# A change to a kernel

A Trainium2 kernel in raw Bass. Each change is traced through the code before it is run; then its result is given, and at the end why.

## The inputs

From the reference program:

~~~python
kernel_name = 'mk_sandwich_d1_jaxref_r8_6673c6'
_drawn_inputs = setup_inputs
def setup_inputs(seed: int=0):
    np.random.seed(seed)
    _w = jnp.asarray
    def _L0_attn_setup():
        import jax, jax.numpy as jnp
        import numpy as np
        N_FILTERS = 128
        N_HEADS = 16
        key = jax.random.key(seed)
        k1, k2, k3 = jax.random.split(key, 3)
        x = jax.random.normal(k1, (8, 128, N_FILTERS), dtype=jnp.float32)
        w_qkv = jax.random.normal(k2, (N_FILTERS, N_FILTERS * 3), dtype=jnp.float32) * (0.02 / N_FILTERS) ** 0.5
        w_out = jax.random.normal(k3, (N_FILTERS, N_FILTERS), dtype=jnp.float32) * (0.02 / N_FILTERS) ** 0.5
        return {'x': x, 'w_qkv': w_qkv, 'w_out': w_out}
    _L0_attn_in = _L0_attn_setup()
    def _L0_ffn_setup():
        import jax, jax.numpy as jnp
        import numpy as np
        B, S, D = (2, 128, 128)
        E, K, F, FS = (8, 2, 64, 128)
        key = jax.random.key(seed)
        ks = jax.random.split(key, 9)
        s = lambda k, shape, fan: jax.random.normal(k, shape, jnp.float32) * fan ** (-0.5)
        return {'x': jax.random.normal(ks[0], (B, S, D), jnp.float32), 'Wr': s(ks[1], (D, E), D), 'Wg': s(ks[2], (E, D, F), D), 'Wu': s(ks[3], (E, D, F), D), 'Wd': s(ks[4], (E, F, D), F), 'Sg': s(ks[5], (D, FS), D), 'Su': s(ks[6], (D, FS), D), 'Sd': s(ks[7], (FS, D), FS), 'expert_bias': jnp.zeros((E,), jnp.float32)}
    _L0_ffn_in = _L0_ffn_setup()
    _d = {'L0_attn_x': _L0_attn_in['x'], 'L0_attn_w_qkv': _L0_attn_in['w_qkv'], 'L0_attn_w_out': _L0_attn_in['w_out'], 'L0_ffn_Wr': _L0_ffn_in['Wr'], 'L0_ffn_Wg': _L0_ffn_in['Wg'], 'L0_ffn_Wu': _L0_ffn_in['Wu'], 'L0_ffn_Wd': _L0_ffn_in['Wd'], 'L0_ffn_Sg': _L0_ffn_in['Sg'], 'L0_ffn_Su': _L0_ffn_in['Su'], 'L0_ffn_Sd': _L0_ffn_in['Sd'], 'L0_ffn_expert_bias': _L0_ffn_in['expert_bias']}
    _x0 = _d['L0_attn_x']
    _d['L0_attn_x'] = jax.random.normal(jax.random.fold_in(jax.random.key(seed), 1), (16, 256, 128), dtype=_x0.dtype)
    del _x0
    return _d
def setup_inputs(seed=0):
    import zlib
    import numpy as np
    out = dict(_drawn_inputs(seed))
    spreads = {'L0_ffn_expert_bias': (0.0, 0.1)}
    factors = {}
    for name, (base, spread) in spreads.items():
        noise = np.random.default_rng([zlib.crc32(name.encode()), seed]).standard_normal(out[name].shape)
        drawn = base * np.exp(spread * noise) if base else spread * noise
        out[name] = jnp.asarray(drawn.astype(out[name].dtype))
    for name, factor in factors.items():
        out[name] = (out[name] * factor).astype(out[name].dtype)
    return out
~~~

## The kernel

This version passes the check below. Parts that the changes do not touch are left out, as marked.

~~~python
from contextlib import ExitStack
import concourse.bass as bass
from concourse import mybir
F32 = mybir.dt.float32
BF16 = mybir.dt.bfloat16
U32 = mybir.dt.uint32
ALU = mybir.AluOpType
ACT = mybir.ActivationFunctionType
AX = mybir.AxisListType
P = 128
EPS = 1e-5
SLOTS = 16
RING = 3
DMA = 16
PARTS_Q = [(0, 3), (0, 2), (0, 1)]
PARTS_K = [(0, 3), (1, 2), (2, 1)]
ROWS = 48
# ... lines 18 to 44 stand in the diff
    NB, N, D = x.shape
    E, _, F = Wg.shape
    H = 16
    DH = D // H
    TT = N // P
    SCALE = float(D) ** -0.5
    STEPS = NB + LAST_LAG
    LOOP_FROM = LAST_LAG + 1
    LOOP_TO = LOOP_FROM + RING * ((NB - LOOP_FROM) // RING)
    assert D == P and N == 256 and 2 * F == P and E == 8 and H * DH == D and NB >= LOOP_TO
    with ExitStack() as ctx:
        def sb(name, shape, dt=F32):
            return ctx.enter_context(nc.sbuf_tensor(name, shape, dt))
        def psum(name, shape):
            return ctx.enter_context(nc.psum_tensor(name, shape, F32))
        def sem(name):
            return ctx.enter_context(nc.semaphore(name))
        wqkv_sb = sb("wqkv_sb", [P, 3 * D])
        wqk_sb = sb("wqk_sb", [P, 2, P])
        wout_sb = sb("wout_sb", [P, D])
        wr_sb = sb("wr_sb", [P, E])
        wg_sb = sb("wg_sb", [P, CHUNKS, P])
        wu_sb = sb("wu_sb", [P, CHUNKS, P])
        wd_sb = sb("wd_sb", [P, CHUNKS, D])
        bias_sb = sb("bias_sb", [P, TT, E])
        ident = sb("ident", [P, P])
        iota_i = sb("iota_i", [P, E], mybir.dt.int32)
        iota = sb("iota", [P, E])
        mhalf = sb("mhalf", [P, TT])
# ... lines 74 to 86 stand in the diff
        pv_sb = sb("pv_sb", [P, 2, N])
        oc = sb("oc", [P, N])
# ... lines 89 to 91 left out
        st = {L: sb(f"st{L}", [P, TT, 6]) for L in (1, 2, 3, 4)}
        mv = {L: sb(f"mv{L}", [P, TT, 2]) for L in (1, 2, 3, 4)}
# ... lines 94 to 103 stand in the diff
        top_v = sb("top_v", [P, TT, 8])
        top_i = sb("top_i", [P, TT, 8], U32)
# ... lines 106 to 114 left out
        th = sb("th", [P, 2, N])
# ... lines 116 to 118 left out
        s1p = [psum(f"s1p{n}", [P, TT, N]) for n in range(2)]
        s2p = [psum(f"s2p{n}", [P, TT, N]) for n in range(2)]
        pvp = psum("pvp", [P, 512])
        bank_a = psum("bank_a", [P, 512])
        bank_d = [psum(f"bank_d{n}", [P, 512]) for n in range(2)]
        qk_dram = [nc.dram_tensor(f"qk_dram{r}", [6, 2, DH, 8, N], BF16).ap() for r in range(RING)]
# ... lines 125 to 128 left out
        w_load = sem("w_load")
# ... lines 130 to 132 left out
        qk_stacked = sem("qk_stacked")
        max_spilled = sem("max_spilled")
        max_stacked = sem("max_stacked")
        pv_spilled = sem("pv_spilled")
        pv_loaded = sem("pv_loaded")
        rw_spilled = sem("rw_spilled")
        rw_loaded = sem("rw_loaded")
# ... lines 140 to 148 left out
        xT_copied = sem("xT_copied")
        qk_done = sem("qk_done")
        part1_done = sem("part1_done")
        rest1_done = sem("rest1_done")
# ... lines 153 to 155 left out
        v_copied = sem("v_copied")
        s1_done = sem("s1_done")
        max_done = sem("max_done")
        maxT_done = sem("maxT_done")
        max1_done = sem("max1_done")
        max_rest_done = sem("max_rest_done")
# ... lines 162 to 165 left out
        pv_done = sem("pv_done")
        pv_copied = sem("pv_copied")
# ... lines 168 to 173 stand in the diff
        router_done = sem("router_done")
        logits_done = sem("logits_done")
# ... lines 176 to 186 left out
        wT_copied = sem("wT_copied")
        gu_done = sem("gu_done")
        tanh_done = sem("tanh_done")
        ha_done = sem("ha_done")
# ... lines 191 to 196 stand in the diff
        vareps_done = {L: sem(f"vareps{L}_done") for L in (1, 2, 3, 4)}
        rstd_done = {L: sem(f"rstd{L}_done") for L in (1, 2, 3, 4)}
        applied = {L: sem(f"applied{L}") for L in (1, 2, 3, 4)}
        block = ctx.enter_context(nc.Block())
        def count(per, b, k=0):
            if isinstance(b, int):
                return per * min(b, NB) + (k if b < NB else 0) if b >= 0 else 0
            return b * per + k if per != 1 else b + k
        def some(n):
            return not isinstance(n, int) or n > 0
        def steps(eng, slots):
            for i in range(LOOP_FROM):
                slots(i, i % RING)
            with eng.Fori(LOOP_FROM, LOOP_TO - RING + 1, RING) as i:
                for r in range(RING):
                    slots(i + r if r else i, (LOOP_FROM + r) % RING)
            for i in range(LOOP_TO, STEPS):
                slots(i, i % RING)
        def live(b):
            return not isinstance(b, int) or 0 <= b < NB
        def due(i, s, name):
            lag, slot = WHEN[name]
# ... lines 219 to 224 stand in the diff
            def load_weights():
                sp.dma_start(wr_sb[:], Wr).then_inc(w_load, DMA)
                sp.dma_start(wg_sb[:, 4, :], Sg).then_inc(w_load, DMA)
                sp.dma_start(wu_sb[:, 4, :], Su).then_inc(w_load, DMA)
                sp.dma_start(wd_sb[:, 4, :], Sd).then_inc(w_load, DMA)
                for e2 in range(2):
                    es = slice(4 * e2, 4 * e2 + 4)
                    half = slice(F * e2, F * e2 + F)
                    sp.dma_start(wg_sb[:, 0:4, half], Wg[es].rearrange("c d f -> d c f")).then_inc(w_load, DMA)
                    sp.dma_start(wu_sb[:, 0:4, half], Wu[es].rearrange("c d f -> d c f")).then_inc(w_load, DMA)
                    sp.dma_start(wd_sb[half, 0:4, :], Wd[es].rearrange("c f d -> f c d")).then_inc(w_load, DMA)
                for t in range(TT):
                    sp.dma_start(bias_sb[:, t, :], bias.rearrange("(a e) -> a e", a=1).broadcast_to([P, E])).then_inc(w_load, DMA)
                for gj in range(8):
                    for u in range(2):
                        sp.dma_start(wout_sb[16 * gj + 8 * u:16 * gj + 8 * u + 8, :],
                                     w_out[64 * u + 8 * gj:64 * u + 8 * gj + 8, :]).then_inc(w_load, DMA)
            def slots(i, r):
                for s in range(SLOTS):
                    if due(i, s, "load_x"):
                        b = i
                        if some(n_wait := count(TT, b)):
                            sp.wait_ge(applied[1], n_wait)
                        sp.dma_start(x_sb[:], x[b].rearrange("(t p) d -> p t d", p=P)).then_inc(x_load, DMA)
# ... lines 249 to 259 stand in the diff
                        for u in range(2):
# ... lines 261 to 271 stand in the diff
                        sp.wait_ge(max3_done, count(1, b, 1))
                        sp.dma_start(max_dram.rearrange("a h n -> h a n"), mparts[:]).then_inc(max_spilled, DMA)
                    if due(i, s, "max_stack"):
                        b = i - lag("max_stack")
                        sp.wait_ge(max_spilled, count(DMA, b, DMA))
                        q = qs[(r - lag("max_stack")) % RING]
                        for u in range(2):
                            sp.dma_start(q[64 * u + ROWS:64 * u + ROWS_MAX], max_dram[:, 8 * u:8 * u + 8, :]).then_inc(max_stacked, DMA)
                    for g in range(2):
                        if due(i, s, f"pv_spill{g}"):
                            b = i - lag(f"pv_spill{g}")
                            sp.wait_ge(pv_copied, count(2, b, g + 1))
                            sp.dma_start(pv_dram[g], pv_sb[:, g, :]).then_inc(pv_spilled, DMA)
                    if due(i, s, "pv_load"):
                        b = i - lag("pv_load")
                        sp.wait_ge(pv_spilled, count(2 * DMA, b, 2 * DMA))
                        rows = pv_dram.rearrange("g (j k) n -> (g j) k n", k=32)
                        sp.dma_start(oc[:], rows[:, 0:16, :]).then_inc(pv_loaded, DMA)
                        sp.dma_start(den[:], rows[:, 16:32, :]).then_inc(pv_loaded, DMA)
                    if due(i, s, "load_x2"):
                        b = i - lag("load_x2")
                        if some(n_wait := count(1, b)):
                            sp.wait_ge(add2_done, n_wait)
                        sp.dma_start(x_res[:], x[b].rearrange("(t p) d -> p t d", p=P)).then_inc(x_res_load, DMA)
                    if due(i, s, "w_spill"):
                        b = i - lag("w_spill")
                        sp.wait_ge(wT_copied, count(1, b, 1))
                        sp.dma_start(rw_dram, rwT[:]).then_inc(rw_spilled, DMA)
                    if due(i, s, "w_load"):
                        b = i - lag("w_load")
                        sp.wait_ge(rw_spilled, count(DMA, b, DMA))
                        for e2 in range(2):
                            src = rw_dram[4 * e2:4 * e2 + 4].rearrange("(a c) n -> a (c n)", a=1).broadcast_to([F, 4 * N])
                            sp.dma_start(rwb[F * e2:F * e2 + F].rearrange("p c n -> p (c n)"), src).then_inc(rw_loaded, DMA)
                    if due(i, s, "store"):
                        b = i - lag("store")
                        sp.wait_ge(add4_done, count(1, b, 1))
                        sp.dma_start(out[b].rearrange("(t p) d -> p t d", p=P), x4[:]).then_inc(stored, DMA)
            steps(sp, slots)
            sp.wait_ge(stored, DMA * NB)
        @block.tensor
        def _(pe):
            pe.wait_ge(consts, 3)
            pe.wait_ge(wqk_done, 2)
            def s1(b, r, k):
                h = head_of(k)
                row = 64 * (h // 8)
                if k == 0:
                    pe.wait_ge(qk_stacked, count(12 * DMA, b, 12 * DMA))
                    pe.wait_ge(ones_done, 1) if isinstance(b, int) and b == 0 else None
                if some(n_wait := count(H, b, k - 1)):
                    pe.wait_ge(max_done, n_wait)
                for c in range(TT):
                    mm = pe.matmul(s1p[k % 2][:, c, :], qs[r][row:row + ROWS, h % 8, c * P:(c + 1) * P],
                                   ks[r][row:row + ROWS, h % 8, :], start=True, stop=True)
                mm.then_inc(s1_done, 1)
            def s2(b, r, k):
                h = head_of(k)
                row = 64 * (h // 8)
                if k == 0:
                    pe.wait_ge(max_stacked, count(2 * DMA, b, 2 * DMA))
                if some(n_wait := count(H, b, k - 1)):
                    pe.wait_ge(exp_done, n_wait)
                for c in range(TT):
                    mm = pe.matmul(s2p[k % 2][:, c, :], ks[r][row:row + ROWS_MAX, h % 8, c * P:(c + 1) * P],
                                   qs[r][row:row + ROWS_MAX, h % 8, :], start=True, stop=True)
                mm.then_inc(s2_done, 1)
            def pv(b, r, g, n):
                u, c = n // TT, n % TT
                if n == 0:
                    pe.wait_ge(exp_done, count(H, b, 8 * g + 8))
                    pe.wait_ge(v_copied, count(1, b, 1))
                    if some(n_wait := count(2, b, g)):
                        pe.wait_ge(pv_copied, n_wait)
                for j in range(4):
                    k = 8 * g + 2 * j + u
                    mm = pe.matmul(pvp[32 * j:32 * j + 32, 0:N], va[r][:, c, k, :], pr[:, k, c * N:(c + 1) * N],
                                   start=(n == 0), stop=(n == 3))
                if n == 3:
                    mm.then_inc(pv_done, 1)
            def slots(i, r):
                for s in range(SLOTS):
                    if due(i, s, "maxT"):
# ... lines 355 to 395 stand in the diff
                    if due(i, s, "proj"):
                        b = i - lag("proj")
# ... lines 398 to 405 stand in the diff
                        mm.then_inc(proj_done, 1)
# ... lines 407 to 413 stand in the diff
                        mm.then_inc(x3T_done, 1)
# ... lines 415 to 422 stand in the diff
                        mm.then_inc(router_done, 1)
                    for n in range(CHUNKS):
                        if due(i, s, f"gu{n}"):
                            b = i - lag(f"gu{n}")
# ... lines 427 to 444 stand in the diff
                    if due(i, s, "down"):
# ... lines 446 to 452 stand in the diff
                                mm = pe.matmul(bank_d[0][:, c * P:(c + 1) * P], src, wd_sb[:, n, :],
                                               start=(n == 0), stop=(n == CHUNKS - 1))
                        mm.then_inc(down_done, 1)
            steps(pe, slots)
        @block.scalar
# ... lines 458 to 466 stand in the diff
                        nc.scalar.activation(pr[:, k, :], s2p[k % 2][:].rearrange("p c n -> p (c n)"),
                                             ACT.Exp, scale=SCALE).then_inc(exp_done, 1)
                    if due(i, s, "max1"):
                        b = i - lag("max1")
# ... lines 471 to 473 left out
                        nc.scalar.activation(mparts[:, 0, :], bank_a[0:H, 0:N], ACT.Copy, scale=-1.0).then_inc(max1_done, 1)
                    if due(i, s, "max2"):
                        b = i - lag("max2")
                        act.wait_ge(max_rest_done, count(1, b, 1))
                        if some(n_wait := count(DMA, b)):
                            act.wait_ge(max_spilled, n_wait)
# ... lines 480 to 488 stand in the diff
                            act.wait_ge(qk_spilled, n_wait)
                        nc.scalar.copy(parts[:, 0:2, :].rearrange("p a n -> p (a n)"), bank_a[:]).then_inc(part1_done, 1)
                    if due(i, s, "part2"):
# ... lines 492 to 502 stand in the diff
                        cp.then_inc(v_copied, 1)
                    for g in range(2):
                        if due(i, s, f"pv_copy{g}"):
                            b = i - lag(f"pv_copy{g}")
                            act.wait_ge(pv_done, count(2, b, g + 1))
# ... lines 508 to 513 stand in the diff
                        if some(n_wait := count(CHUNKS, b)):
                            act.wait_ge(gu_done, n_wait)
                        nc.scalar.copy(x3T[:], bank_d[1][:, 0:N]).then_inc(x3T_copied, 1)
                    for n in range(CHUNKS):
                        if due(i, s, f"tanh{n}"):
                            b = i - lag(f"tanh{n}")
# ... lines 520 to 526 stand in the diff
                        if some(n_wait := count(1, b)):
                            act.wait_ge(gp2_done, n_wait)
                        nc.scalar.activation(ge[:], gd[:], ACT.Exp).then_inc(gexp_done, 1)
                    if due(i, s, "wT_copy"):
                        b = i - lag("wT_copy")
# ... lines 532 to 534 left out
                        nc.scalar.copy(rwT[:], bank_a[0:E, 0:N]).then_inc(wT_copied, 1)
            steps(act, slots)
        @block.vector
        def _(dve):
            for r in range(RING):
# ... lines 540 to 542 left out
            for r in range(RING):
                nc.vector.memset(va[r][:], 0.0).then_inc(zeroed, 1)
            dve.wait_ge(zeroed, RING)
            for r in range(RING):
                dst = va[r][:].rearrange("p c (x u) k -> p (c x) (u k)", u=2)
# ... lines 548 to 551 left out
            for n in range(2):
                nc.vector.tensor_copy(wqk_sb[:, n, :].rearrange("p (u d x) -> p u d x", u=2, d=DH),
                                      wqkv_sb[:, n * D:(n + 1) * D].rearrange("p (u x d) -> p u d x", u=2, x=8)).then_inc(wqk_done, 1)
            dve.wait_ge(iota_i_done, 1)
            nc.vector.tensor_copy(iota[:], iota_i[:]).then_inc(consts, 1)
            def stats(L, b, tiles):
                if some(n_wait := count(TT, b)):
                    dve.wait_ge(aggr_done[L], n_wait)
                for t in range(TT):
                    nc.vector.bn_stats(st[L][:, t, :], tiles(t)).then_inc(stats_done[L], 1)
            def apply(L, b, dst, tiles):
                dve.wait_ge(rstd_done[L], count(1, b, 1))
# ... lines 564 to 571 stand in the diff
                        b = i - lag("max_rest")
# ... lines 573 to 575 left out
                        nc.vector.scalar_tensor_tensor(out=mrest[:], in0=bank_a[0:H, 0:N], scalar=-1.0, in1=mparts[:, 0, :],
                                                       op0=ALU.mult, op1=ALU.subtract).then_inc(max_rest_done, 1)
                    for L in (1, 2, 3, 4):
                        if due(i, s, f"aggr{L}"):
                            b = i - lag(f"aggr{L}")
# ... lines 581 to 593 stand in the diff
                                nc.vector.bn_aggr(mv[L][:, t, :], st[L][:, t, :]).then_inc(aggr_done[L], 1)
                    if due(i, s, "stats1"):
                        dve.wait_ge(x_load, count(DMA, i, DMA))
                        stats(1, i, lambda t: x_sb[:, t, :])
                    if due(i, s, "apply1"):
                        if some(n_wait := count(1, i)):
                            dve.wait_ge(xT_done, n_wait)
                        apply(1, i, xn, lambda t: x_sb[:, t, :])
                    if due(i, s, "rest1"):
# ... lines 603 to 606 left out
                        nc.vector.tensor_tensor(rest[:], bank_a[:], parts[:, 0:2, :].rearrange("p a n -> p (a n)"),
                                                ALU.subtract).then_inc(rest1_done, 1)
                    if due(i, s, "recip"):
                        b = i - lag("recip")
                        dve.wait_ge(pv_loaded, count(2 * DMA, b, 2 * DMA))
                        if some(n_wait := count(1, b)):
                            dve.wait_ge(norm_done, n_wait)
# ... lines 614 to 626 stand in the diff
                        dve.wait_ge(add2_done, count(1, b, 1))
                        stats(3, b, lambda t: x2b[:, t, :])
                    if due(i, s, "apply3"):
                        b = i - lag("apply3")
                        x2b = x2[(r - lag("apply3")) % RING]
                        if some(n_wait := count(1, b)):
                            dve.wait_ge(x3T_done, n_wait)
                        apply(3, b, x3, lambda t: x2b[:, t, :])
                    if due(i, s, "top"):
                        b = i - lag("top")
# ... lines 637 to 639 left out
                        nc.vector.tensor_tensor(lg[:].rearrange("p t e -> p (t e)"), bank_d[0][:, 0:TT * E],
                                                bias_sb[:].rearrange("p t e -> p (t e)"), ALU.add).then_inc(logits_done, 1)
                        dve.wait_ge(consts, 3)
                        dve.wait_ge(logits_done, count(1, b, 1))
# ... lines 644 to 679 left out
                                                        ALU.is_equal, ALU.mult).then_inc(wa_done, 1)
# ... lines 681 to 687 stand in the diff
                            nc.vector.scalar_tensor_tensor(out=ha[:, n % 2, :], in0=th[:, n % 2, :], scalar=1.0, in1=bank[:, 0:N],
                                                           op0=ALU.add, op1=ALU.mult).then_inc(ha_done, 1)
                            dve.wait_ge(ha_done, count(CHUNKS, b, n + 1))
                            if some(n_wait := count(1, b)):
                                dve.wait_ge(down_done, n_wait)
                            nc.vector.scalar_tensor_tensor(out=hb[:, ORDER[n], :], in0=ha[:, n % 2, :], scalar=0.5, in1=bank[:, N:2 * N],
# ... lines 694 to 706 stand in the diff
            nc.gpsimd.memset(ident[:], 0.0).then_inc(ident_zeroed, 1)
            pool.wait_ge(ident_zeroed, 1)
            nc.gpsimd.affine_select(out=ident[:], in_=ident[:], compare_op=ALU.not_equal, fill=1.0, base=0,
# ... lines 710 to 712 left out
            def rstd(L, b):
# ... lines 714 to 718 left out
                if some(n_wait := count(TT, b)):
                    pool.wait_ge(applied[L], n_wait)
# ... lines 721 to 723 left out
            def slots(i, r):
                for s in range(SLOTS):
# ... lines 726 to 741 left out
                    if due(i, s, "norm"):
                        b = i - lag("norm")
                        pool.wait_ge(recip_done, count(1, b, 1))
                        if some(n_wait := count(1, b)):
                            pool.wait_ge(proj_done, n_wait)
                        nc.gpsimd.tensor_tensor(on[:], oc[:], rden[:], ALU.mult).then_inc(norm_done, 1)
                    if due(i, s, "add2"):
                        b = i - lag("add2")
                        pool.wait_ge(applied[2], count(TT, b, TT))
# ... lines 751 to 753 left out
                        nc.gpsimd.tensor_tensor(flat(x2[(r - lag("add2")) % RING]), flat(y2), flat(x_res), ALU.add).then_inc(add2_done, 1)
# ... lines 755 to 761 left out
                    for n in range(4):
                        if due(i, s, f"hw{n}"):
                            b = i - lag(f"hw{n}")
                            if n == 0:
                                pool.wait_ge(rw_loaded, count(2 * DMA, b, 2 * DMA))
# ... lines 767 to 775 left out
                        nc.gpsimd.tensor_tensor(flat(x4), flat(y4), flat(x2[(r - lag("add4")) % RING]), ALU.add).then_inc(add4_done, 1)
# ... lines 777 to 795 left out
~~~

## The check

Each version is built for the chip and then run in the instruction-level simulator with its race detector on. The run must end, and the outputs must be finite and agree with the reference within bounds. A version can fail by a data race, a semaphore race, a deadlock, NaN or inf, wrong values, a read of memory that it has not written, or a refusal by the build. The simulator fills memory that was never written with NaN and refuses most reads of bytes that still belong to an earlier tile.

## Change 1, to the kernel above

~~~diff
--- before.py
+++ after.py
@@ -18,27 +18,27 @@
 ROWS_MAX = 51
 CHUNKS = 5
 ORDER = [4, 0, 1, 2, 3]
-LAST_LAG = 5
-WHEN = {
-    "load_x": (0, 0), "stats1": (0, 2), "aggr1": (0, 3), "rstd1": (0, 2), "apply1": (0, 3), "xT": (0, 4),
-    "xT_copy": (0, 4), "qk": (0, 5), "part1": (0, 5), "rest1": (0, 6), "part2": (0, 7),
-    "part3": (0, 7), "spill": (0, 8), "stack": (0, 10), "v": (0, 13), "v_copy": (0, 14),
-    "maxT": (2, 1), "max1": (2, 1), "max_rest": (2, 2), "max2": (2, 2), "max3": (2, 3),
-    "max_spill": (2, 4), "max_stack": (2, 6),
-    "pv_copy0": (3, 5), "pv_copy1": (3, 13), "pv_spill0": (3, 6), "pv_spill1": (3, 14),
-    "pv_load": (4, 0), "recip": (4, 2), "norm": (4, 3), "proj": (4, 4), "load_x2": (4, 1),
-    "stats2": (4, 5), "aggr2": (4, 6), "rstd2": (4, 5), "apply2": (4, 6), "add2": (4, 6),
-    "stats3": (4, 7), "aggr3": (4, 8), "rstd3": (4, 7), "apply3": (4, 8), "x3T": (4, 9), "x3T_copy": (4, 9),
-    "router": (4, 11), "top": (4, 11), "gate_exp": (4, 12), "gates": (4, 13), "weights": (4, 13),
-    "wT": (4, 15), "wT_copy": (5, 0), "w_spill": (5, 0), "w_load": (5, 2),
-    "gu0": (4, 10), "gu1": (4, 12), "gu2": (4, 13), "gu3": (4, 14), "gu4": (4, 15),
-    "tanh0": (4, 10), "tanh1": (4, 12), "tanh2": (4, 13), "tanh3": (4, 14), "tanh4": (4, 15),
-    "h0": (4, 11), "h1": (4, 13), "h2": (4, 14), "h3": (4, 15), "h4": (5, 0),
-    "hw0": (5, 3), "hw1": (5, 3), "hw2": (5, 4), "hw3": (5, 4), "down": (5, 7),
-    "stats4": (5, 8), "aggr4": (5, 9), "rstd4": (5, 8), "apply4": (5, 9), "add4": (5, 9), "store": (5, 10),
+AT = {
+    "load_x": 0, "stats1": 2, "aggr1": 3, "rstd1": 3, "apply1": 5, "xT": 6, "xT_copy": 6,
+    "qk": 7, "part1": 8, "rest1": 9, "part2": 10, "part3": 11, "spill": 12, "stack": 20,
+    "v": 26, "v_copy": 27,
+    "s1": 27, "maxT": 44, "max1": 44, "max_rest": 45, "max2": 46, "max3": 47,
+    "max_spill": 48, "max_stack": 50,
+    "s2": 53, "pv0": 61, "pv_copy0": 65, "pv_spill0": 66, "pv1": 69, "pv_copy1": 73,
+    "pv_spill1": 74, "pv_load": 76, "recip": 78, "load_x2": 79, "norm": 80,
+    "proj": 82, "proj_copy": 83, "stats2": 84, "aggr2": 85, "rstd2": 85, "apply2": 87, "add2": 87,
+    "stats3": 89, "aggr3": 90, "rstd3": 90, "apply3": 92, "x3T": 93, "x3T_copy": 94,
+    "router": 95, "top": 96, "gate_exp": 97, "gates": 98, "weights": 99, "wT": 100, "wT_copy": 101,
+    "w_spill": 102, "w_load": 104,
+    "gu0": 95, "gu1": 98, "gu2": 100, "gu3": 101, "gu4": 103,
+    "tanh0": 96, "tanh1": 99, "tanh2": 101, "tanh3": 102, "tanh4": 104,
+    "h0": 97, "h1": 100, "h2": 102, "h3": 103, "h4": 105,
+    "hw0": 106, "hw1": 106, "hw2": 107, "hw3": 107, "down": 109, "down_copy": 110,
+    "stats4": 111, "aggr4": 112, "rstd4": 112, "apply4": 114, "add4": 115, "store": 116,
 }
-S2_SLOT = 8
-PV_WHEN = [[(3, 1), (3, 2), (3, 3), (3, 4)], [(3, 9), (3, 10), (3, 11), (3, 12)]]
+WHEN = {name: divmod(at, SLOTS) for name, at in AT.items()}
+LAST_LAG = max(AT.values()) // SLOTS
+BANK = [1, 1, 0, 1, 0]
 def head_of(k):
     return 8 * (k % 2) + k // 2
 def sandwich(nc, x, w_qkv, w_out, Wr, Wg, Wu, Wd, Sg, Su, Sd, bias, out):
@@ -74,13 +74,13 @@
         eps = sb("eps", [P, TT])
         x_sb = sb("x_sb", [P, TT, D])
         xn = sb("xn", [P, TT, D])
-        xT = sb("xT", [P, N])
+        xT = [sb(f"xT{r}", [P, N]) for r in range(RING)]
         parts = sb("parts", [P, 6, N], BF16)
         rest = sb("rest", [P, 2 * N])
         qs = [sb(f"qs{r}", [P, 8, N], BF16) for r in range(RING)]
         ks = [sb(f"ks{r}", [P, 8, N], BF16) for r in range(RING)]
         va = [sb(f"va{r}", [P, TT, H, 32]) for r in range(RING)]
-        mx = sb("mx", [P, TT, H])
+        mx = [sb(f"mx{r}", [P, TT, H]) for r in range(RING)]
         mparts = sb("mparts", [H, 3, N], BF16)
         mrest = sb("mrest", [H, N])
         pr = sb("pr", [P, H, 2 * N])
@@ -94,10 +94,12 @@
         vareps = {L: sb(f"vareps{L}", [P, TT]) for L in (1, 2, 3, 4)}
         rs = {L: sb(f"rs{L}", [P, TT]) for L in (1, 2, 3, 4)}
         x_res = sb("x_res", [P, TT, D])
+        proj = sb("proj", [P, TT, D])
         y2 = sb("y2", [P, TT, D])
         x2 = [sb(f"x2_{r}", [P, TT, D]) for r in range(RING)]
         x3 = sb("x3", [P, TT, D])
         x3T = sb("x3T", [P, N])
+        down = sb("down", [P, TT, D])
         y4 = sb("y4", [P, TT, D])
         x4 = sb("x4", [P, TT, D])
         lg = sb("lg", [P, TT, E])
@@ -168,6 +170,7 @@
         recip_done = sem("recip_done")
         norm_done = sem("norm_done")
         proj_done = sem("proj_done")
+        proj_copied = sem("proj_copied")
         add2_done = sem("add2_done")
         x3T_done = sem("x3T_done")
         x3T_copied = sem("x3T_copied")
@@ -191,6 +194,7 @@
         h_done = sem("h_done")
         hw_done = sem("hw_done")
         down_done = sem("down_done")
+        down_copied = sem("down_copied")
         add4_done = sem("add4_done")
         stats_done = {L: sem(f"stats{L}_done") for L in (1, 2, 3, 4)}
         aggr_done = {L: sem(f"aggr{L}_done") for L in (1, 2, 3, 4)}
@@ -219,6 +223,11 @@
             return slot == s and live(i - lag)
         def lag(name):
             return WHEN[name][0]
+        def turn(i, s, name, count):
+            for n in range(count):
+                l, slot = divmod(AT[name] + n, SLOTS)
+                if slot == s and live(i - l):
+                    yield l, n
         @block.sync
         def _(sp):
             sp.dma_start(wqkv_sb[:], w_qkv).then_inc(wqkv_load, DMA)
@@ -249,11 +258,12 @@
                         if isinstance(i, int) and i == 0:
                             load_weights()
                     if due(i, s, "spill"):
-                        b = i
+                        b = i - lag("spill")
                         sp.wait_ge(part3_done, count(1, b, 1))
                         sp.dma_start(qk_dram[r].rearrange("a u d x n -> (u d x) a n"), parts[:]).then_inc(qk_spilled, DMA)
                     if due(i, s, "stack"):
-                        b = i
+                        b = i - lag("stack")
+                        rb = (r - lag("stack")) % RING
                         if some(n_wait := count(H, b - 2)):
                             sp.wait_ge(s2_done, n_wait)
                         sp.wait_ge(qk_spilled, count(DMA, b, DMA))
@@ -261,11 +271,11 @@
                             row = 64 * u
                             for n in range(3):
                                 first, copies = PARTS_Q[n]
-                                src = qk_dram[r][2 * first:2 * (first + copies):2, u].rearrange("a d x n -> a d (x n)")
-                                sp.dma_start(qs[r][row:row + 8 * copies], src).then_inc(qk_stacked, DMA)
+                                src = qk_dram[rb][2 * first:2 * (first + copies):2, u].rearrange("a d x n -> a d (x n)")
+                                sp.dma_start(qs[rb][row:row + 8 * copies], src).then_inc(qk_stacked, DMA)
                                 first, copies = PARTS_K[n]
-                                src = qk_dram[r][2 * first + 1:2 * first + 2, u].rearrange("a d x n -> a d (x n)").broadcast_to([copies, DH, 8 * N])
-                                sp.dma_start(ks[r][row:row + 8 * copies], src).then_inc(qk_stacked, DMA)
+                                src = qk_dram[rb][2 * first + 1:2 * first + 2, u].rearrange("a d x n -> a d (x n)").broadcast_to([copies, DH, 8 * N])
+                                sp.dma_start(ks[rb][row:row + 8 * copies], src).then_inc(qk_stacked, DMA)
                                 row += 8 * copies
                     if due(i, s, "max_spill"):
                         b = i - lag("max_spill")
@@ -355,41 +365,45 @@
                         b = i - lag("maxT")
                         pe.wait_ge(max_done, count(H, b, H))
                         pe.wait_ge(v_copied, count(1, b + 1, 1))
-                        if some(n_wait := count(1, b - 3, 1)):
-                            pe.wait_ge(wT_copied, n_wait)
+                        if not live(b + 1) and live(b - 4):
+                            pe.wait_ge(wT_copied, count(1, b - 4, 1))
                         for c in range(TT):
-                            mm = pe.transpose(bank_a[0:H, c * P:(c + 1) * P], mx[:, c, :], ident[:])
+                            mm = pe.transpose(bank_a[0:H, c * P:(c + 1) * P], mx[(r - lag("maxT")) % RING][:, c, :], ident[:])
                         mm.then_inc(maxT_done, 1)
-                    if live(i - 1):
-                        s1(i - 1, (r - 1) % RING, s)
-                    b = i - 2 if s >= S2_SLOT else i - 3
-                    if live(b):
-                        s2(b, (r - (2 if s >= S2_SLOT else 3)) % RING, (s - S2_SLOT) % SLOTS)
+                    for l, k in turn(i, s, "s1", H):
+                        s1(i - l, (r - l) % RING, k)
+                    for l, k in turn(i, s, "s2", H):
+                        s2(i - l, (r - l) % RING, k)
                     for g in range(2):
-                        for n in range(4):
-                            l, slot = PV_WHEN[g][n]
-                            if slot == s and live(i - l):
-                                pv(i - l, (r - l) % RING, g, n)
+                        for l, n in turn(i, s, f"pv{g}", 4):
+                            pv(i - l, (r - l) % RING, g, n)
                     if due(i, s, "xT"):
                         b = i
                         pe.wait_ge(applied[1], count(TT, b, TT))
-                        if some(n_wait := count(1, b - 2, 1)):
-                            pe.wait_ge(max_rest_done, n_wait)
-                        if not live(b - 2):
-                            if some(n_wait := count(1, b - 1, 1)):
-                                pe.wait_ge(v_copied, n_wait)
+                        if live(b - 6):
+                            pe.wait_ge(wT_copied, count(1, b - 6, 1))
+                        elif live(b - 3):
+                            pe.wait_ge(max_rest_done, count(1, b - 3, 1))
+                        elif live(b - 2):
+                            pe.wait_ge(v_copied, count(1, b - 2, 1))
+                        elif live(b - 1):
+                            pe.wait_ge(rest1_done, count(1, b - 1, 1))
                         for c in range(TT):
                             mm = pe.transpose(bank_a[:, c * P:(c + 1) * P], xn[:, c, :], ident[:])
                         mm.then_inc(xT_done, 1)
                     if due(i, s, "qk"):
                         pe.wait_ge(xT_copied, count(1, i, 1))
                         for n in range(2):
-                            mm = pe.matmul(bank_a[:, n * N:(n + 1) * N], wqk_sb[:, n, :], xT[:], start=True, stop=True)
+                            mm = pe.matmul(bank_a[:, n * N:(n + 1) * N], wqk_sb[:, n, :], xT[r][:], start=True, stop=True)
                         mm.then_inc(qk_done, 1)
                     if due(i, s, "v"):
-                        pe.wait_ge(rest1_done, count(1, i, 1))
+                        b = i - lag("v")
+                        x_T = xT[(r - lag("v")) % RING]
+                        pe.wait_ge(rest1_done, count(1, b + 1, 1))
+                        if not live(b + 1) and live(b - 5):
+                            pe.wait_ge(wT_copied, count(1, b - 5, 1))
                         for c in range(TT):
-                            mm = pe.matmul(bank_a[:, c * P:(c + 1) * P], xT[:, c * P:(c + 1) * P],
+                            mm = pe.matmul(bank_a[:, c * P:(c + 1) * P], x_T[:, c * P:(c + 1) * P],
                                            wqkv_sb[:, 2 * D:3 * D].rearrange("p (u x d) -> p x u d", u=2, x=8),
                                            start=True, stop=True)
                         mm.then_inc(v_done, 1)
@@ -398,8 +412,8 @@
                         if isinstance(b, int) and b == 0:
                             pe.wait_ge(w_load, DMA * 28)
                         pe.wait_ge(norm_done, count(1, b, 1))
-                        if some(n_wait := count(CHUNKS, b - 1, 4)):
-                            pe.wait_ge(h_done, n_wait)
+                        if some(n_wait := count(1, b)):
+                            pe.wait_ge(logits_done, n_wait)
                         for c in range(TT):
                             mm = pe.matmul(bank_d[0][:, c * P:(c + 1) * P], on[:, c * P:(c + 1) * P], wout_sb[:],
                                            start=True, stop=True)
@@ -407,7 +421,7 @@
                     if due(i, s, "x3T"):
                         b = i - lag("x3T")
                         pe.wait_ge(applied[3], count(TT, b, TT))
-                        if some(n_wait := count(CHUNKS, b)):
+                        if some(n_wait := count(CHUNKS, b - 1, 4)):
                             pe.wait_ge(h_done, n_wait)
                         for c in range(TT):
                             mm = pe.transpose(bank_d[1][:, c * P:(c + 1) * P], x3[:, c, :], ident[:])
@@ -415,8 +429,8 @@
                     if due(i, s, "router"):
                         b = i - lag("router")
                         pe.wait_ge(x3T_copied, count(1, b, 1))
-                        if some(n_wait := count(TT, b)):
-                            pe.wait_ge(applied[4], n_wait)
+                        if some(n_wait := count(1, b)):
+                            pe.wait_ge(down_copied, n_wait)
                         for c in range(TT):
                             mm = pe.matmul(bank_d[0][:, c * E:(c + 1) * E], x3T[:, c * P:(c + 1) * P], wr_sb[:],
                                            start=True, stop=True)
@@ -427,18 +441,19 @@
                             c = ORDER[n]
                             if n == 0:
                                 pe.wait_ge(x3T_copied, count(1, b, 1))
-                            elif n == 1:
-                                pe.wait_ge(logits_done, count(1, b, 1))
+                            elif n == 2:
+                                pe.wait_ge(proj_copied, count(1, b + 1, 1))
+                                if not live(b + 1):
+                                    pe.wait_ge(logits_done, count(1, b, 1))
                             else:
-                                if some(n_wait := count(CHUNKS, b, n - 1)):
-                                    pe.wait_ge(h_done, n_wait)
-                            bank = bank_d[(n + 1) % 2]
+                                pe.wait_ge(h_done, count(CHUNKS, b, {1: 1, 3: 2, 4: 3}[n]))
+                            bank = bank_d[BANK[n]]
                             pe.matmul(bank[:, 0:N], wg_sb[:, c, :], x3T[:], start=True, stop=True)
                             pe.matmul(bank[:, N:2 * N], wu_sb[:, c, :], x3T[:], start=True, stop=True).then_inc(gu_done, 1)
                     if due(i, s, "wT"):
                         b = i - lag("wT")
                         pe.wait_ge(rw_done, count(1, b, 1))
-                        pe.wait_ge(v_copied, count(1, b + 4, 1))
+                        pe.wait_ge(max_rest_done, count(1, b + 3, 1))
                         for c in range(TT):
                             mm = pe.transpose(bank_a[0:E, c * P:(c + 1) * P], rw[:, c, :], ident[:])
                         mm.then_inc(wT_done, 1)
@@ -446,7 +461,6 @@
                         b = i - lag("down")
                         pe.wait_ge(hw_done, count(4, b, 4))
                         pe.wait_ge(h_done, count(CHUNKS, b, CHUNKS))
-                        pe.wait_ge(applied[2], count(TT, b + 1, TT))
                         for c in range(TT):
                             for n in range(CHUNKS):
                                 src = hw[:, n, c * P:(c + 1) * P] if n < 4 else hb[:, 4, c * P:(c + 1) * P]
@@ -458,9 +472,8 @@
         def _(act):
             def slots(i, r):
                 for s in range(SLOTS):
-                    b = i - 2 if s >= S2_SLOT else i - 3
-                    if live(b):
-                        k = (s - S2_SLOT) % SLOTS
+                    for l, k in turn(i, s, "s2", H):
+                        b = i - l
                         act.wait_ge(s2_done, count(H, b, k + 1))
                         if some(n_wait := count(2, b - 1, k // 8 + 1)):
                             act.wait_ge(pv_done, n_wait)
@@ -480,9 +493,9 @@
                         nc.scalar.copy(mparts[:, 1, :], mrest[:]).then_inc(max2_done, 1)
                     if due(i, s, "xT_copy"):
                         act.wait_ge(xT_done, count(1, i, 1))
-                        if some(n_wait := count(1, i)):
+                        if some(n_wait := count(1, i - 2)):
                             act.wait_ge(v_done, n_wait)
-                        nc.scalar.copy(xT[:], bank_a[:, 0:N]).then_inc(xT_copied, 1)
+                        nc.scalar.copy(xT[r][:], bank_a[:, 0:N]).then_inc(xT_copied, 1)
                     if due(i, s, "part1"):
                         act.wait_ge(qk_done, count(1, i, 1))
                         if some(n_wait := count(DMA, i)):
@@ -492,11 +505,11 @@
                         act.wait_ge(rest1_done, count(1, i, 1))
                         nc.scalar.copy(parts[:, 2:4, :].rearrange("p a n -> p (a n)"), rest[:]).then_inc(part2_done, 1)
                     if due(i, s, "v_copy"):
-                        b = i
+                        b = i - lag("v_copy")
                         act.wait_ge(v_done, count(1, b, 1))
                         if some(n_wait := count(2, b - 2)):
                             act.wait_ge(pv_done, n_wait)
-                        dst = va[r][:].rearrange("p c (x u) k -> p (c x) (u k)", u=2)
+                        dst = va[(r - lag("v_copy")) % RING][:].rearrange("p c (x u) k -> p (c x) (u k)", u=2)
                         for u in range(2):
                             cp = nc.scalar.copy(dst[:, :, 40 * u:40 * u + DH],
                                                 bank_a[:, 0:N].rearrange("p (x u d) -> p x u d", u=2, d=DH)[:, :, u, :])
@@ -508,6 +521,18 @@
                             if some(n_wait := count(2 * DMA, b - 1, DMA * (g + 1))):
                                 act.wait_ge(pv_spilled, n_wait)
                             nc.scalar.copy(pv_sb[:, g, :], pvp[:, 0:N]).then_inc(pv_copied, 1)
+                    if due(i, s, "proj_copy"):
+                        b = i - lag("proj_copy")
+                        act.wait_ge(proj_done, count(1, b, 1))
+                        if some(n_wait := count(TT, b)):
+                            act.wait_ge(applied[2], n_wait)
+                        nc.scalar.copy(proj[:].rearrange("p t d -> p (t d)"), bank_d[0][:, 0:N]).then_inc(proj_copied, 1)
+                    if due(i, s, "down_copy"):
+                        b = i - lag("down_copy")
+                        act.wait_ge(down_done, count(1, b, 1))
+                        if some(n_wait := count(TT, b)):
+                            act.wait_ge(applied[4], n_wait)
+                        nc.scalar.copy(down[:].rearrange("p t d -> p (t d)"), bank_d[0][:, 0:N]).then_inc(down_copied, 1)
                     if due(i, s, "x3T_copy"):
                         b = i - lag("x3T_copy")
                         act.wait_ge(x3T_done, count(1, b, 1))
@@ -520,7 +545,7 @@
                             act.wait_ge(gu_done, count(CHUNKS, b, n + 1))
                             if some(n_wait := count(CHUNKS, b, n - 1)):
                                 act.wait_ge(ha_done, n_wait)
-                            nc.scalar.activation(th[:, n % 2, :], bank_d[(n + 1) % 2][:, 0:N], ACT.Tanh, scale=0.5).then_inc(tanh_done, 1)
+                            nc.scalar.activation(th[:, n % 2, :], bank_d[BANK[n]][:, 0:N], ACT.Tanh, scale=0.5).then_inc(tanh_done, 1)
                     if due(i, s, "gate_exp"):
                         b = i - lag("gate_exp")
                         act.wait_ge(gd_done, count(1, b, 1))
@@ -564,8 +589,6 @@
                 for t in range(TT):
                     nc.vector.tensor_scalar(dst[:, t, :], tiles(t), mv[L][:, t, 0:1], rs[L][:, t:t + 1],
                                             ALU.subtract, ALU.mult).then_inc(applied[L], 1)
-            def half(bank):
-                return lambda t: bank[:, t * P:(t + 1) * P]
             def slots(i, r):
                 for s in range(SLOTS):
                     if due(i, s, "max_rest"):
@@ -581,13 +604,13 @@
                             dve.wait_ge(stats_done[L], count(TT, b, TT))
                             if some(n_wait := count(TT, b)):
                                 dve.wait_ge(applied[L], n_wait)
-                    if live(i - 1):
-                        b = i - 1
-                        dve.wait_ge(s1_done, count(H, b, s + 1))
-                        if s == 0:
-                            if some(n_wait := count(1, b)):
+                    for l, k in turn(i, s, "s1", H):
+                        b = i - l
+                        dve.wait_ge(s1_done, count(H, b, k + 1))
+                        if k == 0:
+                            if some(n_wait := count(1, b - 2)):
                                 dve.wait_ge(maxT_done, n_wait)
-                        nc.vector.tensor_reduce(mx[:, :, head_of(s)], s1p[s % 2][:], AX.X, ALU.max).then_inc(max_done, 1)
+                        nc.vector.tensor_reduce(mx[(r - l) % RING][:, :, head_of(k)], s1p[k % 2][:], AX.X, ALU.max).then_inc(max_done, 1)
                     for L in (1, 2, 3, 4):
                         if due(i, s, f"aggr{L}"):
                             for t in range(TT):
@@ -614,13 +637,13 @@
                         nc.vector.reciprocal(rden[:], den[:]).then_inc(recip_done, 1)
                     if due(i, s, "stats2"):
                         b = i - lag("stats2")
-                        dve.wait_ge(proj_done, count(1, b, 1))
-                        stats(2, b, half(bank_d[0]))
+                        dve.wait_ge(proj_copied, count(1, b, 1))
+                        stats(2, b, lambda t: proj[:, t, :])
                     if due(i, s, "apply2"):
                         b = i - lag("apply2")
                         if some(n_wait := count(1, b)):
                             dve.wait_ge(add2_done, n_wait)
-                        apply(2, b, y2, half(bank_d[0]))
+                        apply(2, b, y2, lambda t: proj[:, t, :])
                     if due(i, s, "stats3"):
                         b = i - lag("stats3")
                         x2b = x2[(r - lag("stats3")) % RING]
@@ -681,7 +704,7 @@
                     for n in range(CHUNKS):
                         if due(i, s, f"h{n}"):
                             b = i - lag(f"h{n}")
-                            bank = bank_d[(n + 1) % 2]
+                            bank = bank_d[BANK[n]]
                             dve.wait_ge(tanh_done, count(CHUNKS, b, n + 1))
                             if some(n_wait := count(CHUNKS, b, n - 1)):
                                 dve.wait_ge(h_done, n_wait)
@@ -694,13 +717,13 @@
                                                            op0=ALU.mult, op1=ALU.mult).then_inc(h_done, 1)
                     if due(i, s, "stats4"):
                         b = i - lag("stats4")
-                        dve.wait_ge(down_done, count(1, b, 1))
-                        stats(4, b, half(bank_d[0]))
+                        dve.wait_ge(down_copied, count(1, b, 1))
+                        stats(4, b, lambda t: down[:, t, :])
                     if due(i, s, "apply4"):
                         b = i - lag("apply4")
                         if some(n_wait := count(1, b)):
                             dve.wait_ge(add4_done, n_wait)
-                        apply(4, b, y4, half(bank_d[0]))
+                        apply(4, b, y4, lambda t: down[:, t, :])
             steps(dve, slots)
         @block.gpsimd
         def _(pool):
~~~

### Trace

1. Hunks, in order.
- Constants: `AT` replaces `WHEN`; `LAST_LAG` = 116//16 = 7; `BANK` = [1,1,0,1,0].
- Buffers: `xT` and `mx` become rings of 3; `proj`, `down` are new SBUF tiles; `proj_copied`, `down_copied` are new semaphores; `turn` is a new helper.
- SP: spill and stack take their lag, and stack uses `rb`.
- PE: new bank_a waits in maxT, xT, v, wT; s1, s2, pv go through `turn`; new bank_d waits in proj, x3T, router, gu; down loses its `applied[2]` wait.
- Act: exp through `turn`, ringed xT, ringed va index, two new copies, tanh by `BANK`.
- DVE: s1 maxima into the `mx` ring, stats and apply 2 and 4 from SBUF, h by `BANK`.

2. Loop bounds. LOOP_FROM = 8, LOOP_TO = 8+3*(8//3) = 14, STEPS = 23, NB = 16. The loop runs i = 8 and 11, then 14 to 22 unroll. Ring index is i%3 in all three parts. A symbolic `live` is True; the largest loop lag is 7, so i-7 >= 1, and xT's b-6 >= 2. The assertion holds.

3. `turn` for s1: 27+k gives lag 1 for k=0..4 and lag 2 for k=5..15. It yields exactly one head per slot, with s1(b,15) at 42 and s1(b+1,0) at 43. s2 covers 53..68 likewise. The parameter `count` shadows the function but is called nowhere inside `turn`.

4. bank_a, order in a step i: wT(i-6) slots 4-5, xT(i) and qk(i) 6-9, v(i-1) 10-11, maxT(i-2) 12-13.
- xT(1) waits `rest1_done` 1; xT(2) waits `v_copied` 1; xT(3) waits `max_rest_done` 1; xT(6) waits `wT_copied` 1. Each names the preceding user.
- v(b) waits `rest1_done` b+2; maxT(b) waits `v_copied` b+2; wT(b) waits `max_rest_done` b+4.
- Tail: v(15) in step 16 waits `wT_copied` 11 for wT(10); maxT(15) in step 17 waits 12 for wT(11).
- Could wT(13) overwrite wT(12) before its copy? down(12), earlier on PE, waits hw_done, which follows rw_loaded, rw_spilled and wT_copied of 12. The down wait closes it.

5. bank_d0, order: router(b) 95, logits 96, proj(b+1) 98, copy 99, gu2(b) 100, gu4 103, down 109, copy 110, router(b+1) 111. The waits are logits_done b+1, proj_copied b+2, h_done 3, h_done 5, down_copied b+1. For block 15, gu2 adds logits_done 16. Bank 1: x3T 93, gu0 95, gu1 98, gu3 101; waits are four h of the previous block, x3T_copied, h_done 1, h_done 2. Matmul, tanh and h all use `BANK[n]`. Every successive writer after router(0) names the last reader.

6. Rings. `xT_copy` waits v_done i-2, so v(i-3) has read its slot. The s1 maximum waits maxT_done b-2, so maxT(b-3) has read. stack waits s2 through b-3, whose last head falls in that same slot (68-48 = 20) and depends on no SP work there. v_copy waits pv through b-3. `qk_dram`: spill(b) at 12 follows max_spill(b-3) at 0 on SP, which follows maxT(b-3), hence s1(b-3) and its qk_stacked wait.

7. Removed and new reads. down's `applied[2]` wait protected stats2 and apply2 reading bank_d0; they now read `proj`, and gu2 waits for the copy. `proj` is written by ScalarE before stats2 through proj_copied, and rewritten only after `applied[2]` 2b. `down` has the same pair with `applied[4]`. ScalarE reading PSUM and writing fp32 SBUF is legal. Growth is about 6 KiB per partition; PSUM stays at eight banks.

8. Deadlock. Each printed wait points to an earlier time, or to the same slot with no return: v 26 needs rest1(b+1) 25; maxT 44 needs v_copied(b+1) 43; gu2 100 needs proj_copied(b+1) 99; router needs down_copied one slot before; exp and s1 maxima wait on PE work of their own slot, whose waits are older. No cycle appears.

9. qk_stacked. Can stack(1) help to meet s1(0)'s wait for 192? From stack(2) on, the preceding max_spill is behind PE's qk_stacked wait. Before stack(1), SP waits only for part3(1), load_x's `applied[1]` and qk_spilled, and qk(1) at 23 precedes s1(0) at 27. So no printed semaphore line orders it. Both groups go on the SP queue, with spill(1) and its completed count between them; the Trainium skill's page on DMA says completion on a queue is not FIFO. The passing kernel already contains this shape: pv_copy0 waits pv_spilled for 16 while pv_spill1 may be in flight on the same queue, so this shape alone was not refused there.

10. pv_dram. pv_spill0(b) at 66 rewrites what pv_load(b-1) at 60 reads. Formerly proj(b-1), one slot before pv_copy0(b)'s exp, ordered them; now proj(b-1) is at 66 and pv_copy0 at 65. Is the order kept? recip(b-1) at 62 on DVE precedes the s1(b+2) maximum k=4; PE's s1(b+2,6) at 65 waits for it and precedes s2(b,12), which act waits for before pv_copy0. That closes b <= 13. For b = 14 and 15, s1(b+2) does not exist, and tanh0, router and max_stack waits do not reach recip. For b = 15 only SP queue position separates the earlier read from the later write. The DMA page guarantees earlier reads finished only within one engine's queue.

11. Weighing. Banks, rings, counts and liveness close. The open places are pv_spill0(15) against pv_load(14), a possible data race, and stack(1) against s1(0). Both are same-queue DMA pairs, and the passing kernel shows one such semaphore overlap accepted. The riskiest new access for a pass is gu2 over proj's bank, closed by `pe.wait_ge(proj_copied, count(1, b + 1, 1))`. A pass is narrowly the forecast, with a data race on pv_dram as the main alternative.

Verdict before the run: it passes the check (chance of passing: 54 in 100).

### Result

The version failed with a semaphore race.

~~~text
SemaphoreRace: SP (I-104) increments semaphore 105:qk_stacked from 192 to 208 and is not ordered after PE (I-736)'s wait for it >= 192, which can be met by SP (I-87) (incremented it to 16), SP (I-88) (incremented it to 32), SP (I-89) (incremented it to 48), SP (I-90) (incremented it to 64), SP (I-91) (incremented it to 80), SP (I-92) (incremented it to 96), SP (I-93) (incremented it to 112), SP (I-94) (incremented it to 128), SP (I-95) (incremented it to 144), SP (I-96) (incremented it to 160), SP (I-97) (incremented it to 176), SP (I-98) (incremented it to 192) and also by SP (I-88) (incremented it to 32), SP (I-89) (incremented it to 48), SP (I-90) (incremented it to 64), SP (I-91) (incremented it to 80), SP (I-92) (incremented it to 96), SP (I-93) (incremented it to 112), SP (I-94) (incremented it to 128), SP (I-95) (incremented it to 144), SP (I-96) (incremented it to 160), SP (I-97)
~~~

## Trying a fix

Step 9 found it: SP (I-87) to (I-98) are stack(0)'s twelve increments to 192, (I-104) is stack(1)'s first, to 208, and PE (I-736) is s1(0)'s wait; the message is cut after them. Stack needs the previous group's completion first. Step 10's tail gap remains; `pv_loaded` mends it.

~~~diff
--- before.py
+++ after.py
@@ -268,4 +268,6 @@
                             sp.wait_ge(s2_done, n_wait)
                         sp.wait_ge(qk_spilled, count(DMA, b, DMA))
+                        if some(n_wait := count(12 * DMA, b)):
+                            sp.wait_ge(qk_stacked, n_wait)
                         for u in range(2):
                             row = 64 * u
@@ -519,6 +521,6 @@
                             b = i - lag(f"pv_copy{g}")
                             act.wait_ge(pv_done, count(2, b, g + 1))
-                            if some(n_wait := count(2 * DMA, b - 1, DMA * (g + 1))):
-                                act.wait_ge(pv_spilled, n_wait)
+                            if some(n_wait := count(2 * DMA, b)):
+                                act.wait_ge(pv_loaded, n_wait)
                             nc.scalar.copy(pv_sb[:, g, :], pvp[:, 0:N]).then_inc(pv_copied, 1)
                     if due(i, s, "proj_copy"):
~~~

Every stack group now follows all 12*b earlier increments of 16, so `qk_stacked` is safe. pv_copy of block b follows both loads of b-1, hence both spills, so pv_sb, pv_dram and `pv_spilled` close for blocks 14 and 15 as well. The loads stand at 60 and pv_copy0 at 65, so no wait cycle appears, and no space is added. The remaining risk is a fault in left-out waits that the new schedule exposes; a pass is likely. Chance of passing: 79 in 100.

The patched version passed the check.

The pass confirms the build and the simulated order of the two-hunk patch, which was not run on a chip. It cures the race with real waits. Only stack(1) lacked the order, so `sp.wait_ge(qk_stacked, n_wait)` repeats, for later blocks, an order they already had. The `pv_loaded` hunk closes step 10's tail gap by the code, but no run tested it alone.

## Why change 1 failed

The rule that decides the case: an increment that a wait for at least a count did not count is safe when it is ordered after that wait, or after the increments which the wait counted. The new schedule left stack(1) with neither.

Before the change the first of these held. s1(0) began in step 1 slot 0, and `"qk": (0, 5)` put qk(1) behind it on PE; qk(1) led through part1, rest1, part2 and part3 to spill(1) and stack(1). Now `"qk": 7` puts qk(1) at 7+16 = 23, before s1(0) at `"s1": 27`, and that link is gone. The patched version supplies the second order.

For two DMAs in flight on one semaphore, the Trainium skill's DMA page says a later DMA's early engine completions can fill the count while an earlier one is still landing, with stale data observed on trn2.

The trace in hindsight. Step 9 wrote "no printed semaphore line orders it", then discounted the pair: "The passing kernel already contains this shape: pv_copy0 waits pv_spilled for 16". That precedent was assumed, not traced. In the passing kernel, pv_copy0(1) sits in step 4 slot 5 behind an exp of that slot. The exp needs a PE matmul issued after proj(0) in slot 4. proj(0) needs `norm_done`, hence `recip`, `pv_loaded` and SP's wait for `pv_spilled` 32. Both spills were complete before ScalarE's wait, so the shape was ordered. Step 10 names that very proj link. Asking what ordered stack(1) before the change would have shown the lost qk(1) link.

Step 11 then weighed an open finding as accepted. Step 7's growth figure is also wrong, without effect on the result: two more `xT` slots (2 KiB), two more `mx` slots (256 bytes), `proj` and `down` (1 KiB each) add 4.25 KiB per partition, not about 6.

Step 10's own suspicion, pv_spill0(15) against pv_load(14), was never reported by a run. The patched version does not have it: pv_copy0(15) waits `pv_loaded` for 32*15 = 480, and pv_spill0(15) waits for that copy.

To carry over. When a schedule change moves a producer chain ahead of a consumer's wait on one engine, check for each shared DMA semaphore what now holds the next block's increments behind that wait, or behind the increments it counts. A precedent in the passing kernel counts only after its own ordering chain is traced.
